# A change to a kernel

A Trainium2 kernel in raw Bass. Each change is traced through the code before it is run; then its result is given, and at the end why.

## The reference

~~~python
import numpy as np
import jax
import jax.numpy as jnp
def _softmax(x, axis=-1):
    return jax.nn.softmax(x, axis=axis)
def _gelu(x):
    return jax.nn.gelu(x, approximate=True)
def _silu(x):
    return jax.nn.silu(x)
def _sigmoid(x):
    return jax.nn.sigmoid(x)
def _layernorm(x, axis=-1, eps=1e-05):
    m = jnp.mean(x, axis=axis, keepdims=True)
    v = jnp.var(x, axis=axis, keepdims=True)
    return (x - m) / jnp.sqrt(v + eps)
def _scatter_add(tgt, idx, src, axis=0):
    return tgt.at[idx].add(src)
def _segment_sum(src, seg, n):
    return jax.ops.segment_sum(src, seg, n)
kernel_name = 'mk_adj_preln_d1_adj_r2_f6f162'
def setup_inputs(seed: int=0):
    np.random.seed(seed)
    _w = jnp.asarray
    def _rec_inputs():
        import jax
        import jax.numpy as jnp
        _gk = jax.random.key(seed)
        x = 7.22e-05 + 1 * jax.random.normal(jax.random.fold_in(_gk, 1), (1354, 512), jnp.float32)
        _a = jax.random.bernoulli(jax.random.fold_in(_gk, 2), 0.00295421, (1354, 1354))
        _a = jnp.logical_or(_a, jnp.swapaxes(_a, -1, -2))
        _a = jnp.logical_or(_a, jnp.eye(1354, dtype=bool))
        _af = _a.astype(jnp.float32)
        _d = jnp.maximum(_af.sum(-1), 1.0) ** (-0.5)
        _af = _af * _d[..., :, None] * _d[..., None, :]
        adj = _af
        return (x, adj)
    x, adj = _rec_inputs()
    def _L0_gnn_setup():
        import jax, jax.numpy as jnp
        import numpy as np
        N = 4096
        D = 512
        def adjacent_mat(adj):
            adj = adj + jnp.eye(adj.shape[0], dtype=adj.dtype)
            deg = jnp.sum(adj, axis=1)
            dinv = jnp.where(deg > 0, deg ** (-0.5), 0.0).astype(adj.dtype)
            return dinv[:, None] * adj * dinv[None, :]
        key = jax.random.key(seed)
        k1, k2 = jax.random.split(key)
        x = jax.random.normal(k1, (N, D), dtype=jnp.float32)
        Coefficient2 = 1e-08 * jnp.ones((N, N), dtype=jnp.float32)
        A = jax.random.uniform(k2, (N, N), dtype=jnp.float32)
        return {'x': x, 'Coefficient2': Coefficient2, 'A': A}
    _L0_gnn_all = _L0_gnn_setup()
    _L0_gnn_in = {k: v for k, v in _L0_gnn_all.items() if k in ()}
    del _L0_gnn_all
    return {'x': x, 'adj': adj}
def reference(x, adj):
    import jax
    import jax.numpy as jnp
    def _L0_gnn_ref(x, Coefficient2, A):
        import jax, jax.numpy as jnp
        import numpy as np
        N = 4096
        D = 512
        def adjacent_mat(adj):
            adj = adj + jnp.eye(adj.shape[0], dtype=adj.dtype)
            deg = jnp.sum(adj, axis=1)
            dinv = jnp.where(deg > 0, deg ** (-0.5), 0.0).astype(adj.dtype)
            return dinv[:, None] * adj * dinv[None, :]
        A_c = jax.lax.stop_gradient(A)
        adj = adjacent_mat((A_c + A_c.T) * 0.5)
        y = Coefficient2 @ adj
        y = y @ x
        return y
    h = jnp.maximum(_layernorm(x, axis=-1), 0.0)
    x = x + _L0_gnn_ref(h, adj, adj)
    return x
_drawn_inputs = setup_inputs
def setup_inputs(seed=0):
    import zlib
    import numpy as np
    out = dict(_drawn_inputs(seed))
    spreads = {}
    factors = {}
    for name, (base, spread) in spreads.items():
        noise = np.random.default_rng([zlib.crc32(name.encode()), seed]).standard_normal(out[name].shape)
        drawn = base * np.exp(spread * noise) if base else spread * noise
        out[name] = jnp.asarray(drawn.astype(out[name].dtype))
    for name, factor in factors.items():
        out[name] = (out[name] * factor).astype(out[name].dtype)
    return out
~~~

## The kernel

This version passes the check below. Parts that the changes do not touch are left out, as marked.

~~~python
import concourse.bass as bass
from concourse import mybir
from contextlib import ExitStack
P = 128
def graph_layer(nc: bass.Bass, x: bass.AP, A: bass.AP, AT_in: bass.AP, x_t: bass.AP, out_t: bass.AP):
    f32 = mybir.dt.float32
    f32r = mybir.dt.float32r
    ALU = mybir.AluOpType
    ACT = mybir.ActivationFunctionType
    D, N = out_t.shape
    NB = -(-N // P)
    FULL = NB - 1
    TAIL = N - FULL * P
    DUP = P - TAIL
    MIX = 3 * TAIL - P
    YROWS = A.shape[0] - NB * P
    X, Y = FULL, NB
    LO = 8
    LOC = LO * P
    HIC = N - LOC
    SECOND = [*range(LO, NB - 2), NB - 1, NB - 2]
    DB = D // P
    PIECE = 512
    PER_SLOT = 3
    HB = FULL // 2
    HALF = D // 2
    M1, M2 = slice(0, PIECE), slice(PIECE, 2 * PIECE)
    CLASSIC = 0
    P1 = CLASSIC + NB
    P2 = P1 + HB
    P6 = P2 + HB
    TAIL_11 = P6 + HB
    P7 = TAIL_11 + 1
    TAIL_2 = P7 + HB
    P4 = TAIL_2 + 1
# ... lines 36 to 38 left out
    NPIECES = P3 + HB
    BLOCK_ORDER = ((0, 1), (2,), (3, 4))
    REST_EARLY = 3 * P
    AROWS = 6
    XBUFS = 3
    SLOTS = 3
    WARM = (14, 4, 3, 2)
    BY_KIND = 6
    TAIL_SHIFT = 16
    EPS = 1e-5
    TINY = 1.1754943508222875e-38
    FIRST_CUTS = ((0, 5 * P), (5 * P, LOC), (LOC, N))
    def rows_of(b):
        return YROWS if b == Y else P
    def cols_of(i):
        return TAIL if i == NB - 1 else P
    ctx = ExitStack()
    with ctx:
        def sb(name, shape, dt):
            return ctx.enter_context(nc.sbuf_tensor(name, shape, dt))
        def sem(name):
            return ctx.enter_context(nc.semaphore(name))
        def next_offset():
            return -(-nc.sbuf_base // 32) * 32
        def at(name, shape, dt, offset):
            return nc.alloc_sbuf_tensor_at(name, shape, dt, offset=offset)
        z_at = next_offset()
        sb("zone_z", [P, NB * 2 * D], f32)
        g_at = next_offset()
        sb("zone_g", [P, NB * 2 * D], f32)
        S = at("S", [P, AROWS, N], f32, z_at)
# ... lines 70 to 72 left out
        z = at("z", [P, NB, 2, D], f32r, z_at)
        g = at("g", [P, NB, 2, D], f32r, g_at)
        x_res = at("x_res", [P, DB, N], f32, g_at)
        t_sum = at("t_sum", [P, 4, HB, HALF], f32, g_at + DB * N * 4)
        AT = sb("AT", [P, NB + 1, N], f32)
        S_hi_at = next_offset()
        sb("zone_S_hi", [P, (NB + 1) * HIC], f32)
        S_hi = at("S_hi", [P, NB + 1, HIC], f32, S_hi_at)
        t_even = sb("t_even", [P, 2, HB, HALF], f32r)
        t_odd = at("t_odd", [P, 2, HB, HALF], f32r, S_hi_at)
        p1_copy = sb("p1_copy", [P, 2, PIECE], f32)
        sb("pad", [P, 16], f32)
        ring = sb("ring", [P, SLOTS, 2, PER_SLOT * PIECE], f32r)
# ... lines 86 to 100 left out
        d_scale = sb("d_scale", [P, NB], f32)
# ... lines 102 to 104 left out
        bank = [ctx.enter_context(nc.psum_tensor(f"bank{b}", [P, D], f32)) for b in range(8)]
# ... lines 106 to 111 left out
        res_done = sem("res_done")
# ... lines 113 to 124 left out
        row_summed = sem("row_summed")
# ... lines 126 to 144 left out
        rests = sem("rests")
        chunk_used = sem("chunk_used")
        bank_done = sem("bank_done")
        z_head = sem("z_head")
        drained = sem("drained")
# ... lines 150 to 158 left out
        p1_copied = sem("p1_copied")
        p1_added = sem("p1_added")
# ... lines 161 to 163 left out
        s1_made = sem("s1_made")
        s2_made = sem("s2_made")
        s3_made = sem("s3_made")
        s4_made = sem("s4_made")
        tail_difference = sem("tail_difference")
        t1_step = sem("t1_step")
        t2_step = sem("t2_step")
        t3_step = sem("t3_step")
        t4_step = sem("t4_step")
        t_head = sem("t_head")
        t_ready = sem("t_ready")
        C_SECOND = FULL + 1
        C_THIRD = C_SECOND + len(SECOND)
        PIECES = PER_SLOT * SLOTS
        LAST_OF = {P1 - 1: (classic_done, DB), P2 - 1: (p1_done, 2), P7 - 2: (p6_done, 2), TAIL_11: (c11_done, 2),
                   TAIL_2 - 1: (p7_done, 2), P5 - 1: (c21_done, 2), TAIL_12 - 1: (p5_done, 2)}
        def wait_slot(engine, c):
            before = c - SLOTS
            if before == FULL:
                engine.wait_ge(bank_done, LO)
            elif before >= 0:
                engine.wait_ge(chunk_used, before + 1 if before < FULL else before)
        def column(c):
            i = SECOND[c - C_SECOND]
            return (i - LO) * P, cols_of(i), TAIL_SHIFT if i == NB - 1 else 0
        def piece(q):
            slot = (C_SECOND + q // PER_SLOT) % SLOTS
            at_col = q % PER_SLOT * 2 * PIECE
            both = ring.rearrange("p s t c -> p s (t c)")[:, slot, at_col:at_col + 2 * PIECE]
            return both.rearrange("p (t c) -> p t c", t=2)
        def wait_piece_free(engine, q):
            before = q - PIECES
            if before < 0:
                engine.wait_ge(chunk_used, C_SECOND + q // PER_SLOT)
            elif before in LAST_OF:
                engine.wait_ge(*LAST_OF[before])
            else:
                engine.wait_ge(piece_used, before + 1 - sum(last < before for last in LAST_OF))
        def half_of_z(k_half, f_half, part):
            return z[:, k_half * HB:(k_half + 1) * HB, part, f_half * HALF:(f_half + 1) * HALF].bitcast(f32)
        block = ctx.enter_context(nc.Block())
        @block.sync
        def _(sp):
            def fetch_x(b):
                r = rows_of(b)
                if b >= XBUFS:
                    sp.wait_ge(xr_ready, b - XBUFS + 1)
                sp.dma_start(x_in[0:r, b % XBUFS, :], x[b * P:b * P + r, :]).then_inc(load_x[b], 16)
            def fetch_second_row():
                sp.dma_start(S[:, 1, 0:LOC], A[P:2 * P, 0:LOC]).then_inc(load_row[0], 16)
                sp.dma_start(AT[:, 1, 0:LOC], AT_in[P:2 * P, 0:LOC]).then_inc(load_turned_row[0], 16)
                sp.dma_start(S[:, 1, LOC:N], A[P:2 * P, LOC:N]).then_inc(load_second_hi, 16)
                sp.dma_start(AT[:, 1, LOC:N], AT_in[P:2 * P, LOC:N]).then_inc(load_second_hi, 16)
            fetch_x(0)
            for j, (c0, c1) in enumerate(FIRST_CUTS):
                sp.dma_start(AT[:, 0, c0:c1], AT_in[0:P, c0:c1]).then_inc(load_first_turned[j], 16)
            for b in range(1, NB + 1):
                r = rows_of(b)
                fetch_x(b)
                if b >= AROWS:
                    sp.wait_ge(rests, b - AROWS + 1)
                if b == 1:
                    fetch_second_row()
                    continue
                sp.dma_start(S[0:r, b % AROWS, :], A[b * P:b * P + r, :]).then_inc(load_row[b - 1], 16)
                sp.dma_start(AT[0:r, b, :], AT_in[b * P:b * P + r, :]).then_inc(load_turned_row[b - 1], 16)
            sp.wait_ge(drained, LO + SECOND.index(NB - 1) + 1)
            sp.dma_start(z[TAIL:P, X, 0, :].bitcast(f32), rest_tail[0:DUP, :].bitcast(f32)).then_inc(tail_z_done, 16)
            sp.dma_start(z[TAIL:MIX, X, 1, :].bitcast(f32),
                         rest_tail[DUP:TAIL, :].bitcast(f32)).then_inc(tail_z_done, 16)
            sp.wait_ge(chunk_used, C_THIRD - 1)
            sp.dma_start(x_res[:, :, :], x_t.rearrange("(j p) n -> p j n", p=P)).then_inc(res_done, 16)
            def store(count, j, cols):
                sp.wait_ge(result, count)
                sp.dma_start(out_t[j * P:(j + 1) * P, cols], x_res[:, j, cols]).then_inc(out_done, 16)
            for j in range(DB):
                store(j + 1, j, slice(LOC, N))
            store(DB + 1, 0, M1)
            store(DB + 2, 1, M1)
            store(DB + 3, 0, M2)
            store(DB + 4, 1, M2)
            store(DB + 5, 2, M2)
            store(DB + 6, 3, M2)
            store(DB + 7, 2, M1)
            store(DB + 8, 3, M1)
            sp.wait_ge(out_done, (DB + 8) * 16)
        @block.gpsimd
        def _(pool):
# ... lines 252 to 256 left out
            def add_diagonal(b):
                r = rows_of(b)
                pool.wait_ge(load_row[b - 1], 16)
                if b == 1:
                    pool.wait_ge(g_head, 1)
                if b < FULL:
                    blocks, eye = S[:, b % AROWS, b * P:(b + 1) * P], eye2[:, :]
                else:
                    pool.wait_ge(tail_eyes_ready, 4)
                    blocks, eye = S[0:r, b % AROWS, FULL * P:N], (eye2_x if b == X else eye2_y)[0:r, :]
                nc.gpsimd.tensor_tensor(blocks, blocks, eye, ALU.add).then_inc(diag_added, 1)
# ... lines 268 to 277 left out
            def powers(b):
                r = rows_of(b)
                pool.wait_ge(squares_ready, b + 1)
                nc.gpsimd.tensor_scalar(base[0:r, b, 0:1], squares[0:r, b:b + 1], 1.0 / D, EPS,
                                        ALU.mult, ALU.add).then_inc(var_ready, 1)
                pool.wait_ge(var_ready, b + 1)
                pool.wait_ge(degree_ready, b + 1)
                nc.gpsimd.tensor_tensor(power[0:r, b, :], base[0:r, b, :], neg_half[0:r, :],
                                        ALU.pow).then_inc(power_ready, 1)
# ... lines 287 to 309 left out
            tail_masks()
            pool.wait_ge(eye_ready, 1)
            first_powers()
            add_diagonal(1)
            for b in range(1, NB + 1):
                powers(b)
                if b < NB:
                    add_diagonal(b + 1)
            def make_s1(k):
                nc.gpsimd.tensor_tensor(AT[:, k, M2], AT[:, k, M2], AT[:, HB + k, M2], ALU.add).then_inc(s1_made, 1)
            def make_s2(k):
                pool.wait_ge(s1_made, k + 1)
                pool.wait_ge(rests, C_THIRD + P1 + k + 1)
                nc.gpsimd.tensor_tensor(AT[:, k, M1], AT[:, k, M2], AT[:, k, M1], ALU.subtract).then_inc(s2_made, 1)
            def make_s4(k):
                pool.wait_ge(s2_made, k + 1)
                pool.wait_ge(rests, C_THIRD + P2 + k + 1)
                nc.gpsimd.tensor_tensor(AT[:, HB + k, M1], AT[:, HB + k, M1], AT[:, k, M1],
                                        ALU.subtract).then_inc(s4_made, 1)
            def make_s3(k):
                pool.wait_ge(s4_made, k + 1)
                pool.wait_ge(rests, C_THIRD + P6 + k + 1)
                nc.gpsimd.tensor_tensor(AT[:, k, M1], AT[:, HB + k, M2], AT[:, k, M1], ALU.subtract).then_inc(s3_made, 1)
            def make_t3():
                pool.wait_ge(drained, NB)
                pool.wait_ge(chunk_used, C_THIRD - 1)
                t3 = t_sum[:, 2]
                nc.gpsimd.tensor_tensor(t3, half_of_z(1, 1, 0), half_of_z(0, 1, 0), ALU.subtract).then_inc(t3_step, 1)
                pool.wait_ge(t3_step, 1)
                nc.gpsimd.tensor_tensor(t3, t3, half_of_z(1, 1, 1), ALU.add).then_inc(t3_step, 1)
                pool.wait_ge(t3_step, 2)
                nc.gpsimd.tensor_tensor(t3, t3, half_of_z(0, 1, 1), ALU.subtract).then_inc(t3_step, 1)
            def make_t4():
                pool.wait_ge(t2_step, 2)
                t4 = t_sum[:, 3]
                nc.gpsimd.tensor_tensor(t4, half_of_z(1, 0, 0), t_sum[:, 1], ALU.subtract).then_inc(t4_step, 1)
                pool.wait_ge(t4_step, 1)
                nc.gpsimd.tensor_tensor(t4, t4, half_of_z(1, 0, 1), ALU.add).then_inc(t4_step, 1)
            def add_p1(j0, cols):
                nc.gpsimd.tensor_tensor(x_res[:, j0:j0 + 2, cols], x_res[:, j0:j0 + 2, cols], p1_copy[:, :, :],
                                        ALU.add).then_inc(p1_added, 1)
            def subtract_tails():
                pool.wait_ge(rests, C_THIRD + TAIL_11 + 1)
                nc.gpsimd.tensor_tensor(AT[:, X, M1], AT[:, X, M1], AT[:, X, M2],
                                        ALU.subtract).then_inc(tail_difference, 1)
                nc.gpsimd.tensor_tensor(AT[0:MIX, Y, M1], AT[0:MIX, Y, M1], AT[0:MIX, Y, M2],
                                        ALU.subtract).then_inc(tail_difference, 1)
            pool.wait_ge(row_summed, 2 * NB + 2)
            for k in range(HB):
                make_s1(k)
            make_t3()
            for k in range(HB):
                make_s2(k)
            for k in range(HB):
                make_s4(k)
            make_t4()
            for k in range(HB):
                make_s3(k)
            pool.wait_ge(res_done, 16)
            pool.wait_ge(p1_copied, 2)
            add_p1(2, M1)
            add_p1(2, M2)
            subtract_tails()
            add_p1(0, M2)
        @block.scalar
        def _(act):
            def x_moments(b):
                r = rows_of(b)
                if b >= XBUFS:
                    act.wait_ge(g_ready, b - XBUFS + 1)
                act.wait_ge(load_x[b], 16)
                nc.scalar.activation(xr[0:r, b % XBUFS, :], x_in[0:r, b % XBUFS, :], ACT.Copy,
                                     accum_out=x_sum[0:r, b:b + 1]).then_inc(x_summed, 1)
                act.wait_ge(x_summed, b + 1)
                nc.scalar.mul(minus_mean[0:r, b:b + 1], x_sum[0:r, b:b + 1], -1.0 / D).then_inc(mean_ready, 1)
            def x_centre(b):
                r = rows_of(b)
                act.wait_ge(mean_ready, b + 1)
                nc.scalar.activation(xr[0:r, b % XBUFS, :], x_in[0:r, b % XBUFS, :], ACT.Square,
                                     bias=minus_mean[0:r, b:b + 1],
                                     accum_out=squares[0:r, b:b + 1]).then_inc(squares_ready, 1)
                act.wait_ge(squares_ready, b + 1)
                nc.scalar.activation(xr[0:r, b % XBUFS, :], x_in[0:r, b % XBUFS, :], ACT.Relu,
                                     bias=minus_mean[0:r, b:b + 1]).then_inc(xr_ready, 1)
            def head_first_row():
                act.wait_ge(first_summed, 1)
                c1 = FIRST_CUTS[0][1]
                nc.scalar.copy(ring[:, 0, 0, 0:c1], S[:, 0, 0:c1]).then_inc(first_head, 1)
                act.wait_ge(row_summed, 1)
                nc.scalar.copy(ring[:, 0, 0, c1:LOC], S[:, 0, c1:LOC]).then_inc(heads, 1)
            def head_row(k):
                wait_slot(act, k)
                act.wait_ge(row_summed, 2 * k + 1)
                nc.scalar.copy(ring[:, k % SLOTS, 0, 0:LOC], S[:, k % AROWS, 0:LOC]).then_inc(heads, 1)
            def scale_g(b):
                r = rows_of(b)
                act.wait_ge(scale_ready, b + 1)
                act.wait_ge(xr_ready, b + 1)
                w = HALF if b == 1 else D
                nc.scalar.activation(g[0:r, min(b, FULL), b - min(b, FULL), 0:w], xr[0:r, b % XBUFS, 0:w], ACT.Copy,
                                     scale=g_scale[0:r, b:b + 1]).then_inc(g_head, 1)
            def head_column(c):
                c0, cols, shift = column(c)
                wait_slot(act, c)
                v = ring[:, c % SLOTS, 0, shift:shift + NB * P].rearrange("p (k c) -> p k c", c=P)
                nc.scalar.copy(v[:, :, 0:cols], S_hi[:, 0:NB, c0:c0 + cols]).then_inc(heads, 1)
            def head_piece(q, k, cols):
                wait_piece_free(act, q)
                nc.scalar.copy(piece(q)[:, 0, 0:cols.stop - cols.start], AT[:, k, cols]).then_inc(heads, 1)
            def head_classic(k):
                head_piece(CLASSIC + k, k, slice(LOC, N))
            def head_p1(k):
                head_piece(P1 + k, k, M1)
            def head_p2(k):
                head_piece(P2 + k, HB + k, M1)
            def head_p6(k):
                act.wait_ge(s2_made, k + 1)
                head_piece(P6 + k, k, M1)
            def head_p7(k):
                act.wait_ge(s3_made, k + 1)
                head_piece(P7 + k, k, M1)
            def head_p4(k):
                head_piece(P4 + k, HB + k, M2)
            def head_p5(k):
                act.wait_ge(s1_made, k + 1)
                head_piece(P5 + k, k, M2)
            def head_p3(k):
                act.wait_ge(s4_made, k + 1)
                head_piece(P3 + k, HB + k, M1)
            def head_t(dst, t):
                nc.scalar.copy(dst[:, 0], t_sum[:, t]).then_inc(t_head, 1)
            def copy_p1():
                for j in range(2):
                    act.wait_ge(p1_done, j + 1)
                    nc.scalar.copy(p1_copy[:, j, :], bank[j][:, :]).then_inc(p1_copied, 1)
            def z_evac(i, src):
                r = cols_of(i)
                for part in (0,) if i < FULL else (0, 1):
                    nc.scalar.activation(z[0:r, i, part, :], src[0:r, :], ACT.Copy,
                                         scale=d_scale[0:r, i:i + 1]).then_inc(z_head, 1)
            for j, (c0, c1) in enumerate(FIRST_CUTS):
                act.dma_start(S[:, 0, c0:c1], A[0:P, c0:c1]).then_inc(load_first[j], 16)
# ... lines 452 to 469 left out
            scale_g(Y)
            act.wait_ge(row_summed, 2 * NB + 2)
            head_column(C_SECOND)
            head_column(C_SECOND + 1)
            act.wait_ge(rests, FULL + 1)
            act.wait_ge(g_ready, NB + 1)
            act.wait_ge(d_ready, NB)
            for i in range(LO):
                act.wait_ge(bank_done, i + 1)
                z_evac(i, bank[i])
            head_column(C_SECOND + 2)
            for s, i in enumerate(SECOND):
                act.wait_ge(chunk_used, C_SECOND + s)
                z_evac(i, bank[s])
                for k in range(s * PER_SLOT, (s + 1) * PER_SLOT):
                    head_classic(k)
            head_classic(X - 1)
            head_classic(X)
            for k in range(HB - 1):
                head_p1(k)
            act.wait_ge(t2_step, 2)
            head_t(t_even, 1)
            head_p1(HB - 1)
            for k in range(HB):
                head_p2(k)
            act.wait_ge(t3_step, 3)
            head_t(t_odd, 2)
            for k in range(HB - 1):
                head_p6(k)
            copy_p1()
# ... lines 500 to 503 left out
            head_piece(TAIL_2, X, M2)
            head_p4(0)
            head_p4(1)
            act.wait_ge(t4_step, 2)
            act.wait_ge(p6_done, 2)
            head_t(t_even, 3)
            for k in range(2, HB):
                head_p4(k)
            head_p5(0)
            head_p5(1)
            head_p5(2)
            act.wait_ge(t1_step, 3)
            act.wait_ge(p7_done, 2)
            head_t(t_odd, 0)
            head_p5(3)
            head_p5(4)
            act.wait_ge(tail_difference, 2)
            head_piece(TAIL_12, X, M1)
            for k in range(HB):
                head_p3(k)
        @block.vector
        def _(dve):
            def add_first_rows():
                dve.wait_ge(load_first[0], 16)
                dve.wait_ge(eye_ready, 1)
                nc.vector.tensor_tensor(S[:, 0, 0:P], S[:, 0, 0:P], eye2[:, :], ALU.add).then_inc(first_diag_added, 1)
                dve.wait_ge(first_diag_added, 1)
                for j, signal in enumerate((first_summed, row_summed)):
# ... lines 532 to 567 left out
            def scales(b):
                r = rows_of(b)
                dve.wait_ge(power_ready, b + 1)
                dve.wait_ge(positive_ready, b + 1)
                nc.vector.tensor_scalar(g_scale[0:r, b:b + 1], power[0:r, b, 1:2], positive[0:r, b:b + 1],
                                        power[0:r, b, 0:1], ALU.mult, ALU.mult).then_inc(scale_ready, 1)
            def first_g_factor():
                dve.wait_ge(first_rstd_ready, 1)
                dve.wait_ge(positive_ready, 1)
                nc.vector.tensor_tensor(first_factor[:, :], power[:, 0, 0:1], positive[:, 0:1],
                                        ALU.mult).then_inc(first_factor_ready, 1)
            def head_of_first_g():
                dve.wait_ge(xr_ready, 1)
                dve.wait_ge(first_factor_ready, 1)
                dve.wait_ge(power_ready, 1)
                nc.vector.tensor_scalar(g[:, 0, 0, :], xr[:, 0, :], power[:, 0, 1:2], first_factor[:, :],
                                        ALU.mult, ALU.mult).then_inc(g_head, 1)
            def right_of_second_g():
                dve.wait_ge(xr_ready, 2)
                dve.wait_ge(scale_ready, 2)
                nc.vector.tensor_scalar(g[:, 1, 0, HALF:D], xr[:, 1, HALF:D], g_scale[:, 1:2], None,
                                        ALU.mult).then_inc(second_g_right, 1)
            def rest_first_row(c0, c1, signal):
                nc.vector.tensor_tensor(ring[:, 0, 1, c0:c1], S[:, 0, c0:c1], ring[:, 0, 0, c0:c1].bitcast(f32),
                                        ALU.subtract).then_inc(signal, 1)
            def z_scale(b):
                nc.vector.tensor_tensor(d_scale[:, b:b + 1], power[:, b, 1:2], positive[:, b:b + 1],
                                        ALU.mult).then_inc(d_ready, 1)
            def rest_row(k):
                dve.wait_ge(heads, k + 1)
                nc.vector.tensor_tensor(ring[:, k % SLOTS, 1, 0:LOC], S[:, k % AROWS, 0:LOC],
                                        ring[:, k % SLOTS, 0, 0:LOC].bitcast(f32), ALU.subtract).then_inc(rests, 1)
            def mixed_tail(dst, head, source):
                return nc.vector.scalar_tensor_tensor(out=dst, in0=head, scalar=minus_rests[0:MIX, :], in1=source,
                                                      op0=ALU.mult, op1=ALU.add)
            def rest_tail_row():
                dve.wait_ge(heads, X + 1)
                dve.wait_ge(masks_ready, 3)
                mixed_tail(ring[0:MIX, X % SLOTS, 1, 0:LOC], ring[0:MIX, X % SLOTS, 0, 0:LOC].bitcast(f32),
                           S[0:MIX, Y % AROWS, 0:LOC]).then_inc(rests, 1)
# ... lines 608 to 627 left out
            def rest_column(c):
                c0, cols, shift = column(c)
                dve.wait_ge(heads, c + 1)
                v = ring[:, c % SLOTS, :, shift:shift + NB * P].rearrange("p t (k c) -> p t k c", c=P)
                nc.vector.tensor_tensor(v[:, 1, 0:FULL, 0:cols], S_hi[:, 0:FULL, c0:c0 + cols],
                                        v[:, 0, 0:FULL, 0:cols].bitcast(f32), ALU.subtract)
                mixed_tail(v[0:MIX, 1, FULL, 0:cols], v[0:MIX, 0, FULL, 0:cols].bitcast(f32),
                           S_hi[0:MIX, Y, c0:c0 + cols]).then_inc(rests, 1)
            def rest_piece(q, k, cols):
                both, w = piece(q), cols.stop - cols.start
                dve.wait_ge(heads, C_THIRD + q + 1)
                nc.vector.tensor_tensor(both[:, 1, 0:w], AT[:, k, cols], both[:, 0, 0:w].bitcast(f32),
                                        ALU.subtract).then_inc(rests, 1)
            def rest_tail_piece(q, cols):
                both, w = piece(q), cols.stop - cols.start
                dve.wait_ge(heads, C_THIRD + q + 1)
                mixed_tail(both[0:MIX, 1, 0:w], both[0:MIX, 0, 0:w].bitcast(f32), AT[0:MIX, Y, cols]).then_inc(rests, 1)
            def rest_classic(k):
                rest_piece(CLASSIC + k, k, slice(LOC, N))
            def rest_t(dst, t, count):
                dve.wait_ge(t_head, count)
                nc.vector.tensor_tensor(dst[:, 1], t_sum[:, t], dst[:, 0].bitcast(f32), ALU.subtract).then_inc(t_ready, 1)
            def add_bank(src, j, cols, signal):
                return nc.vector.tensor_tensor(x_res[:, j, cols], x_res[:, j, cols], src, ALU.add).then_inc(signal, 1)
            def z_rest(i, src, so_far):
                r = cols_of(i)
                dst = z[0:r, i, 1, :] if i < FULL else rest_tail[0:r, :]
                dve.wait_ge(z_head, so_far)
                nc.vector.scalar_tensor_tensor(out=dst, in0=src[0:r, :], scalar=d_scale[0:r, i:i + 1],
                                               in1=z[0:r, i, 0, :].bitcast(f32), op0=ALU.mult,
                                               op1=ALU.subtract).then_inc(drained, 1)
            nc.vector.memset(g[:, FULL, 0, :].bitcast(f32), 1.0).then_inc(warm_ready, 1)
            add_first_rows()
# ... lines 661 to 693 left out
            dve.wait_ge(d_ready, NB)
            for i in range(LO):
                z_rest(i, bank[i], i + 1)
            rest_column(C_SECOND + 2)
            so_far = LO
            for s, i in enumerate(SECOND):
                so_far += 1 if i < FULL else 2
                z_rest(i, bank[s], so_far)
                for k in range(s * PER_SLOT, (s + 1) * PER_SLOT):
                    rest_classic(k)
            dve.wait_ge(chunk_used, C_THIRD - 1)
            t1, t2 = t_sum[:, 0], t_sum[:, 1]
            rest_classic(X - 1)
            nc.vector.tensor_tensor(t1, half_of_z(0, 1, 0), half_of_z(0, 0, 0), ALU.subtract).then_inc(t1_step, 1)
            rest_tail_piece(CLASSIC + X, slice(LOC, N))
            dve.wait_ge(t1_step, 1)
            nc.vector.tensor_tensor(t1, t1, half_of_z(0, 1, 1), ALU.add).then_inc(t1_step, 1)
            rest_piece(P1, 0, M1)
            dve.wait_ge(t1_step, 2)
            nc.vector.tensor_tensor(t1, t1, half_of_z(0, 0, 1), ALU.subtract).then_inc(t1_step, 1)
            rest_piece(P1 + 1, 1, M1)
            dve.wait_ge(t1_step, 3)
            nc.vector.tensor_tensor(t2, half_of_z(1, 1, 0), t1, ALU.subtract).then_inc(t2_step, 1)
            rest_piece(P1 + 2, 2, M1)
            dve.wait_ge(t2_step, 1)
            nc.vector.tensor_tensor(t2, t2, half_of_z(1, 1, 1), ALU.add).then_inc(t2_step, 1)
            rest_piece(P1 + 3, 3, M1)
            rest_piece(P1 + 4, 4, M1)
            rest_t(t_even, 1, 1)
            rest_piece(P2, HB, M1)
            rest_piece(P2 + 1, HB + 1, M1)
            rest_piece(P2 + 2, HB + 2, M1)
            dve.wait_ge(res_done, 16)
            for j in range(DB):
                dve.wait_ge(classic_done, j + 1)
                add_bank(bank[4 + j][:, 0:HIC], j, slice(LOC, N), result)
            rest_piece(P2 + 3, HB + 3, M1)
            rest_piece(P2 + 4, HB + 4, M1)
            rest_t(t_odd, 2, 2)
            for k in range(HB):
                rest_piece(P6 + k, k, M1)
            rest_tail_piece(TAIL_11, M1)
            for k in range(HB):
                rest_piece(P7 + k, k, M1)
            rest_tail_piece(TAIL_2, M2)
            rest_piece(P4, HB, M2)
            for j in range(2):
                dve.wait_ge(p6_done, j + 1)
                dve.wait_ge(p1_added, 1)
                add_bank(bank[2 + j][:, :], 2 + j, M1, p6_added)
            rest_piece(P4 + 1, HB + 1, M2)
            for j in range(2):
                dve.wait_ge(c11_done, j + 1)
                add_bank(bank[j][:, :], j, M1, result)
            rest_t(t_even, 3, 3)
            for k in range(2, HB):
                rest_piece(P4 + k, HB + k, M2)
            rest_piece(P5, 0, M2)
            rest_piece(P5 + 1, 1, M2)
            for j in range(2):
                dve.wait_ge(p7_done, j + 1)
                dve.wait_ge(p1_added, 2)
                add_bank(bank[2 + j][:, :], 2 + j, M2, p7_added)
            rest_piece(P5 + 2, 2, M2)
            rest_t(t_odd, 0, 4)
            rest_piece(P5 + 3, 3, M2)
            rest_piece(P5 + 4, 4, M2)
            rest_tail_piece(TAIL_12, M1)
            rest_piece(P3, HB, M1)
            rest_piece(P3 + 1, HB + 1, M1)
            for j in range(2):
                dve.wait_ge(c21_done, j + 1)
                dve.wait_ge(p1_added, 3)
                add_bank(bank[2 + j][:, :], j, M2, result)
            for k in range(2, HB):
# ... lines 769 to 778 left out
        def _(pe):
            def product(dst, c, at_col, m, rhs, r, parts, first, final):
                stationary = ring[0:r, c % SLOTS, parts[0], at_col:at_col + m]
                return nc.tensor.matmul(dst, stationary, rhs[0:r, parts[1], :], start=first, stop=final)
# ... lines 783 to 802 left out
            def tail_step():
                pe.wait_ge(rests, X + 1)
                pe.wait_ge(g_ready, NB + 1)
                for half in (range(LO // 2), range(LO // 2, LO)):
                    for i in half:
                        product(bank[i][:, :], X, i * P, P, g[:, FULL], P, (0, 0), False, False)
                    for i in half:
                        product(bank[i][:, :], X, i * P, P, g[:, FULL], MIX, (1, 1), False,
                                True).then_inc(bank_done, 1)
            def second(c, dst, m):
                pe.wait_ge(rests, c + 1)
                shift = column(c)[2]
                for k in range(NB):
                    ways = ((0, 0), (0, 1), (1, 0)) if k < FULL else ((0, 0), (1, 1))
                    for parts in ways:
                        last = product(dst, c, shift + k * P, m, g[:, k], MIX if parts == (1, 1) else P, parts,
                                       k == 0 and parts == (0, 0), k == FULL and parts == ways[-1])
                last.then_inc(chunk_used, 1)
            def with_full_block(dst, q, w, stationary, first, final, reopened=False):
                moving = piece(q)
                for parts in ((0, 0), (0, 1), (1, 0)):
                    last = nc.tensor.matmul(dst, stationary(parts[0]), moving[:, parts[1], 0:w],
                                            start=first and parts == (0, 0), stop=final and parts == (1, 0),
                                            skip_group_check=reopened)
                return last
            def with_tail(dst, q, w, j, first, final, reopened=False):
                both = piece(q)
                nc.tensor.matmul(dst, z[:, X, 0, j * P:(j + 1) * P], both[:, 0, 0:w], start=first, stop=False,
                                 skip_group_check=reopened)
                return nc.tensor.matmul(dst, z[0:MIX, X, 1, j * P:(j + 1) * P], both[0:MIX, 1, 0:w], start=False,
                                        stop=final, skip_group_check=reopened)
            def wait_piece(q):
                pe.wait_ge(rests, C_THIRD + q + 1)
            def strassen(at_bank, q0, of_z, opens, done, free=None):
                for ks in BLOCK_ORDER:
                    wait_piece(q0 + ks[-1])
                    for j in range(2):
                        if free is not None and ks[0] == 0:
                            pe.wait_ge(free, j + 1)
                        for k in ks:
# ... lines 843 to 850 left out
                            elif j == 1:
                                last.then_inc(piece_used, 1)
            def of_z(k_half, f_half):
                return lambda k, j, part: z[:, k_half * HB + k, part, f_half * HALF + j * P:f_half * HALF + (j + 1) * P]
            def of_t(t):
                return lambda k, j, part: t[:, part, k, j * P:(j + 1) * P]
            for ready, count in zip((warm_ready, row_summed, degree_ready, power_ready), WARM):
                pe.wait_ge(ready, 1)
                for _ in range(count):
                    nc.tensor.matmul(bank[LO - 1][:, :], g[:, FULL, 0, 0:P], g[:, FULL, 0, :], start=True, stop=True)
            for k in range(FULL):
                step(k)
            tail_step()
            for s, i in enumerate(SECOND):
                pe.wait_ge(drained, s + 1)
                second(C_SECOND + s, bank[s][0:cols_of(i), :], cols_of(i))
            pe.wait_ge(drained, LO)
            for k in range(NB):
                wait_piece(CLASSIC + k)
                if k == LO:
                    pe.wait_ge(drained, LO + 1)
                if k == FULL - 1:
                    pe.wait_ge(drained, NB)
                if k == FULL:
                    pe.wait_ge(tail_z_done, 32)
                for j in range(DB):
                    dst = bank[4 + j][:, 0:HIC]
                    if k == FULL:
                        with_tail(dst, CLASSIC + k, HIC, j, False, True).then_inc(classic_done, 1)
                        continue
                    last = with_full_block(dst, CLASSIC + k, HIC,
# ... lines 882 to 885 left out
            strassen(0, P2, of_z(1, 0), False, None, free=p1_copied)
            pe.wait_ge(t_ready, 1)
            strassen(2, P6, of_t(t_even), True, p6_done)
            wait_piece(TAIL_11)
# ... lines 890 to 910 left out
def kernel(x, adj):
# ... lines 912 to 922 left out
    def blocks(a):
        return np.ascontiguousarray(np.pad(a[order], ((0, -len(order) % 32), (0, 0))))
    arrays, args = {}, []
    for name, a in (("x", blocks(x)), ("adj", blocks(adj)), ("adj_t", blocks(adj.T)),
                    ("x_t", np.ascontiguousarray(x.T))):
        arrays[f"in_{name}_dram"] = a
        args.append(nc.dram_tensor(f"in_{name}_dram", a.shape, mybir.dt.from_np(a.dtype), kind="ExternalInput").ap())
    args.append(nc.dram_tensor("out_t_dram", (x.shape[1], n), mybir.dt.float32, kind="ExternalOutput").ap())
# ... lines 931 to 934 left out
~~~

## The check

Each version is built for the chip and then run in the instruction-level simulator with its race detector on. The run must end, and the outputs must be finite and agree with the reference within bounds. A version can fail by a data race, a semaphore race, a deadlock, NaN or inf, wrong values, a read of memory that it has not written, or a refusal by the build. The simulator fills memory that was never written with NaN and refuses most reads of bytes that still belong to an earlier tile.

## Change 1, to the kernel above

~~~diff
--- before.py
+++ after.py
@@ -73,13 +73,14 @@
         z = at("z", [P, NB, 2, D], f32r, z_at)
         g = at("g", [P, NB, 2, D], f32r, g_at)
         x_res = at("x_res", [P, DB, N], f32, g_at)
-        t_sum = at("t_sum", [P, 4, HB, HALF], f32, g_at + DB * N * 4)
+        t_even = at("t_even", [P, 2, HB, HALF], f32r, g_at + DB * N * 4)
+        t_odd = at("t_odd", [P, 2, HB, HALF], f32r, g_at + (DB * N + 2 * HB * HALF) * 4)
         AT = sb("AT", [P, NB + 1, N], f32)
         S_hi_at = next_offset()
         sb("zone_S_hi", [P, (NB + 1) * HIC], f32)
         S_hi = at("S_hi", [P, NB + 1, HIC], f32, S_hi_at)
-        t_even = sb("t_even", [P, 2, HB, HALF], f32r)
-        t_odd = at("t_odd", [P, 2, HB, HALF], f32r, S_hi_at)
+        t13 = sb("t13", [P, 2, HB, HALF], f32)
+        t24 = at("t24", [P, 2, HB, HALF], f32, S_hi_at)
         p1_copy = sb("p1_copy", [P, 2, PIECE], f32)
         sb("pad", [P, 16], f32)
         ring = sb("ring", [P, SLOTS, 2, PER_SLOT * PIECE], f32r)
@@ -166,10 +167,11 @@
         s3_made = sem("s3_made")
         s4_made = sem("s4_made")
         tail_difference = sem("tail_difference")
-        t1_step = sem("t1_step")
-        t2_step = sem("t2_step")
-        t3_step = sem("t3_step")
-        t4_step = sem("t4_step")
+        z_copied = sem("z_copied")
+        t1_made = sem("t1_made")
+        t2_made = sem("t2_made")
+        t3_made = sem("t3_made")
+        t4_made = sem("t4_made")
         t_head = sem("t_head")
         t_ready = sem("t_ready")
         C_SECOND = FULL + 1
@@ -199,8 +201,6 @@
                 engine.wait_ge(*LAST_OF[before])
             else:
                 engine.wait_ge(piece_used, before + 1 - sum(last < before for last in LAST_OF))
-        def half_of_z(k_half, f_half, part):
-            return z[:, k_half * HB:(k_half + 1) * HB, part, f_half * HALF:(f_half + 1) * HALF].bitcast(f32)
         block = ctx.enter_context(nc.Block())
         @block.sync
         def _(sp):
@@ -315,62 +315,6 @@
                 powers(b)
                 if b < NB:
                     add_diagonal(b + 1)
-            def make_s1(k):
-                nc.gpsimd.tensor_tensor(AT[:, k, M2], AT[:, k, M2], AT[:, HB + k, M2], ALU.add).then_inc(s1_made, 1)
-            def make_s2(k):
-                pool.wait_ge(s1_made, k + 1)
-                pool.wait_ge(rests, C_THIRD + P1 + k + 1)
-                nc.gpsimd.tensor_tensor(AT[:, k, M1], AT[:, k, M2], AT[:, k, M1], ALU.subtract).then_inc(s2_made, 1)
-            def make_s4(k):
-                pool.wait_ge(s2_made, k + 1)
-                pool.wait_ge(rests, C_THIRD + P2 + k + 1)
-                nc.gpsimd.tensor_tensor(AT[:, HB + k, M1], AT[:, HB + k, M1], AT[:, k, M1],
-                                        ALU.subtract).then_inc(s4_made, 1)
-            def make_s3(k):
-                pool.wait_ge(s4_made, k + 1)
-                pool.wait_ge(rests, C_THIRD + P6 + k + 1)
-                nc.gpsimd.tensor_tensor(AT[:, k, M1], AT[:, HB + k, M2], AT[:, k, M1], ALU.subtract).then_inc(s3_made, 1)
-            def make_t3():
-                pool.wait_ge(drained, NB)
-                pool.wait_ge(chunk_used, C_THIRD - 1)
-                t3 = t_sum[:, 2]
-                nc.gpsimd.tensor_tensor(t3, half_of_z(1, 1, 0), half_of_z(0, 1, 0), ALU.subtract).then_inc(t3_step, 1)
-                pool.wait_ge(t3_step, 1)
-                nc.gpsimd.tensor_tensor(t3, t3, half_of_z(1, 1, 1), ALU.add).then_inc(t3_step, 1)
-                pool.wait_ge(t3_step, 2)
-                nc.gpsimd.tensor_tensor(t3, t3, half_of_z(0, 1, 1), ALU.subtract).then_inc(t3_step, 1)
-            def make_t4():
-                pool.wait_ge(t2_step, 2)
-                t4 = t_sum[:, 3]
-                nc.gpsimd.tensor_tensor(t4, half_of_z(1, 0, 0), t_sum[:, 1], ALU.subtract).then_inc(t4_step, 1)
-                pool.wait_ge(t4_step, 1)
-                nc.gpsimd.tensor_tensor(t4, t4, half_of_z(1, 0, 1), ALU.add).then_inc(t4_step, 1)
-            def add_p1(j0, cols):
-                nc.gpsimd.tensor_tensor(x_res[:, j0:j0 + 2, cols], x_res[:, j0:j0 + 2, cols], p1_copy[:, :, :],
-                                        ALU.add).then_inc(p1_added, 1)
-            def subtract_tails():
-                pool.wait_ge(rests, C_THIRD + TAIL_11 + 1)
-                nc.gpsimd.tensor_tensor(AT[:, X, M1], AT[:, X, M1], AT[:, X, M2],
-                                        ALU.subtract).then_inc(tail_difference, 1)
-                nc.gpsimd.tensor_tensor(AT[0:MIX, Y, M1], AT[0:MIX, Y, M1], AT[0:MIX, Y, M2],
-                                        ALU.subtract).then_inc(tail_difference, 1)
-            pool.wait_ge(row_summed, 2 * NB + 2)
-            for k in range(HB):
-                make_s1(k)
-            make_t3()
-            for k in range(HB):
-                make_s2(k)
-            for k in range(HB):
-                make_s4(k)
-            make_t4()
-            for k in range(HB):
-                make_s3(k)
-            pool.wait_ge(res_done, 16)
-            pool.wait_ge(p1_copied, 2)
-            add_p1(2, M1)
-            add_p1(2, M2)
-            subtract_tails()
-            add_p1(0, M2)
         @block.scalar
         def _(act):
             def x_moments(b):
@@ -436,8 +380,11 @@
             def head_p3(k):
                 act.wait_ge(s4_made, k + 1)
                 head_piece(P3 + k, HB + k, M1)
-            def head_t(dst, t):
-                nc.scalar.copy(dst[:, 0], t_sum[:, t]).then_inc(t_head, 1)
+            def copy_z(i, src):
+                nc.scalar.activation(t13[:, :, i, :], src.rearrange("p (h c) -> p h c", h=2), ACT.Copy,
+                                     scale=d_scale[:, i:i + 1]).then_inc(z_copied, 1)
+            def head_t(dst, source):
+                nc.scalar.copy(dst[:, 0], source).then_inc(t_head, 1)
             def copy_p1():
                 for j in range(2):
                     act.wait_ge(p1_done, j + 1)
@@ -477,6 +424,8 @@
             for i in range(LO):
                 act.wait_ge(bank_done, i + 1)
                 z_evac(i, bank[i])
+                if i < HB:
+                    copy_z(i, bank[i])
             head_column(C_SECOND + 2)
             for s, i in enumerate(SECOND):
                 act.wait_ge(chunk_used, C_SECOND + s)
@@ -487,13 +436,14 @@
             head_classic(X)
             for k in range(HB - 1):
                 head_p1(k)
-            act.wait_ge(t2_step, 2)
-            head_t(t_even, 1)
+            act.wait_ge(chunk_used, C_THIRD - 1)
+            act.wait_ge(t2_made, HB)
+            head_t(t_even, t24[:, 0])
             head_p1(HB - 1)
             for k in range(HB):
                 head_p2(k)
-            act.wait_ge(t3_step, 3)
-            head_t(t_odd, 2)
+            act.wait_ge(t3_made, HB)
+            head_t(t_odd, t13[:, 1])
             for k in range(HB - 1):
                 head_p6(k)
             copy_p1()
@@ -504,17 +454,16 @@
             head_piece(TAIL_2, X, M2)
             head_p4(0)
             head_p4(1)
-            act.wait_ge(t4_step, 2)
+            act.wait_ge(t4_made, HB)
             act.wait_ge(p6_done, 2)
-            head_t(t_even, 3)
+            head_t(t_even, t24[:, 1])
             for k in range(2, HB):
                 head_p4(k)
             head_p5(0)
             head_p5(1)
             head_p5(2)
-            act.wait_ge(t1_step, 3)
             act.wait_ge(p7_done, 2)
-            head_t(t_odd, 0)
+            head_t(t_odd, t13[:, 0])
             head_p5(3)
             head_p5(4)
             act.wait_ge(tail_difference, 2)
@@ -644,9 +593,47 @@
                 mixed_tail(both[0:MIX, 1, 0:w], both[0:MIX, 0, 0:w].bitcast(f32), AT[0:MIX, Y, cols]).then_inc(rests, 1)
             def rest_classic(k):
                 rest_piece(CLASSIC + k, k, slice(LOC, N))
-            def rest_t(dst, t, count):
+            def less_half(out, src, f_half, i, other, signal):
+                nc.vector.scalar_tensor_tensor(out=out, in0=src[:, f_half * HALF:(f_half + 1) * HALF],
+                                               scalar=d_scale[:, i:i + 1], in1=other, op0=ALU.mult,
+                                               op1=ALU.subtract).then_inc(signal, 1)
+            def make_t1(k, src):
+                dve.wait_ge(z_copied, k + 1)
+                less_half(t13[:, 0, k, :], src, 1, k, t13[:, 0, k, :], t1_made)
+            def make_t234(k, src):
+                i = HB + k
+                dve.wait_ge(t1_made, k + 1)
+                less_half(t24[:, 0, k, :], src, 1, i, t13[:, 0, k, :], t2_made)
+                less_half(t13[:, 1, k, :], src, 1, i, t13[:, 1, k, :], t3_made)
+                dve.wait_ge(t2_made, k + 1)
+                less_half(t24[:, 1, k, :], src, 0, i, t24[:, 0, k, :], t4_made)
+            def rest_t(dst, source, count):
                 dve.wait_ge(t_head, count)
-                nc.vector.tensor_tensor(dst[:, 1], t_sum[:, t], dst[:, 0].bitcast(f32), ALU.subtract).then_inc(t_ready, 1)
+                nc.vector.tensor_tensor(dst[:, 1], source, dst[:, 0].bitcast(f32), ALU.subtract).then_inc(t_ready, 1)
+            def make_s1(k):
+                nc.vector.tensor_tensor(AT[:, k, M2], AT[:, k, M2], AT[:, HB + k, M2], ALU.add).then_inc(s1_made, 1)
+            def make_s2(k):
+                dve.wait_ge(s1_made, k + 1)
+                dve.wait_ge(rests, C_THIRD + P1 + k + 1)
+                nc.vector.tensor_tensor(AT[:, k, M1], AT[:, k, M2], AT[:, k, M1], ALU.subtract).then_inc(s2_made, 1)
+            def make_s4(k):
+                dve.wait_ge(s2_made, k + 1)
+                dve.wait_ge(rests, C_THIRD + P2 + k + 1)
+                nc.vector.tensor_tensor(AT[:, HB + k, M1], AT[:, HB + k, M1], AT[:, k, M1],
+                                        ALU.subtract).then_inc(s4_made, 1)
+            def make_s3(k):
+                dve.wait_ge(s4_made, k + 1)
+                dve.wait_ge(rests, C_THIRD + P6 + k + 1)
+                nc.vector.tensor_tensor(AT[:, k, M1], AT[:, HB + k, M2], AT[:, k, M1], ALU.subtract).then_inc(s3_made, 1)
+            def add_p1(j0, cols):
+                nc.vector.tensor_tensor(x_res[:, j0:j0 + 2, cols], x_res[:, j0:j0 + 2, cols], p1_copy[:, :, :],
+                                        ALU.add).then_inc(p1_added, 1)
+            def subtract_tails():
+                dve.wait_ge(rests, C_THIRD + TAIL_11 + 1)
+                nc.vector.tensor_tensor(AT[:, X, M1], AT[:, X, M1], AT[:, X, M2],
+                                        ALU.subtract).then_inc(tail_difference, 1)
+                nc.vector.tensor_tensor(AT[0:MIX, Y, M1], AT[0:MIX, Y, M1], AT[0:MIX, Y, M2],
+                                        ALU.subtract).then_inc(tail_difference, 1)
             def add_bank(src, j, cols, signal):
                 return nc.vector.tensor_tensor(x_res[:, j, cols], x_res[:, j, cols], src, ALU.add).then_inc(signal, 1)
             def z_rest(i, src, so_far):
@@ -694,46 +681,52 @@
             dve.wait_ge(d_ready, NB)
             for i in range(LO):
                 z_rest(i, bank[i], i + 1)
+                if i < HB:
+                    make_t1(i, bank[i])
             rest_column(C_SECOND + 2)
+            dve.wait_ge(rests, C_THIRD)
+            for i in range(HB, LO):
+                make_t234(i - HB, bank[i])
             so_far = LO
             for s, i in enumerate(SECOND):
                 so_far += 1 if i < FULL else 2
                 z_rest(i, bank[s], so_far)
+                if i < FULL:
+                    make_t234(i - HB, bank[s])
                 for k in range(s * PER_SLOT, (s + 1) * PER_SLOT):
                     rest_classic(k)
-            dve.wait_ge(chunk_used, C_THIRD - 1)
-            t1, t2 = t_sum[:, 0], t_sum[:, 1]
+            for k in range(HB):
+                make_s1(k)
             rest_classic(X - 1)
-            nc.vector.tensor_tensor(t1, half_of_z(0, 1, 0), half_of_z(0, 0, 0), ALU.subtract).then_inc(t1_step, 1)
             rest_tail_piece(CLASSIC + X, slice(LOC, N))
-            dve.wait_ge(t1_step, 1)
-            nc.vector.tensor_tensor(t1, t1, half_of_z(0, 1, 1), ALU.add).then_inc(t1_step, 1)
-            rest_piece(P1, 0, M1)
-            dve.wait_ge(t1_step, 2)
-            nc.vector.tensor_tensor(t1, t1, half_of_z(0, 0, 1), ALU.subtract).then_inc(t1_step, 1)
-            rest_piece(P1 + 1, 1, M1)
-            dve.wait_ge(t1_step, 3)
-            nc.vector.tensor_tensor(t2, half_of_z(1, 1, 0), t1, ALU.subtract).then_inc(t2_step, 1)
-            rest_piece(P1 + 2, 2, M1)
-            dve.wait_ge(t2_step, 1)
-            nc.vector.tensor_tensor(t2, t2, half_of_z(1, 1, 1), ALU.add).then_inc(t2_step, 1)
-            rest_piece(P1 + 3, 3, M1)
+            for k in range(HB - 1):
+                rest_piece(P1 + k, k, M1)
+                make_s2(k)
+            rest_t(t_even, t24[:, 0], 1)
             rest_piece(P1 + 4, 4, M1)
-            rest_t(t_even, 1, 1)
-            rest_piece(P2, HB, M1)
-            rest_piece(P2 + 1, HB + 1, M1)
-            rest_piece(P2 + 2, HB + 2, M1)
+            make_s2(4)
+            for k in range(3):
+                rest_piece(P2 + k, HB + k, M1)
+                make_s4(k)
             dve.wait_ge(res_done, 16)
             for j in range(DB):
                 dve.wait_ge(classic_done, j + 1)
                 add_bank(bank[4 + j][:, 0:HIC], j, slice(LOC, N), result)
-            rest_piece(P2 + 3, HB + 3, M1)
-            rest_piece(P2 + 4, HB + 4, M1)
-            rest_t(t_odd, 2, 2)
+            for k in range(3, HB):
+                rest_piece(P2 + k, HB + k, M1)
+                make_s4(k)
+            rest_t(t_odd, t13[:, 1], 2)
             for k in range(HB):
                 rest_piece(P6 + k, k, M1)
+                make_s3(k)
+            dve.wait_ge(p1_copied, 2)
+            add_p1(2, M1)
             rest_tail_piece(TAIL_11, M1)
-            for k in range(HB):
+            rest_piece(P7, 0, M1)
+            rest_piece(P7 + 1, 1, M1)
+            add_p1(2, M2)
+            subtract_tails()
+            for k in range(2, HB):
                 rest_piece(P7 + k, k, M1)
             rest_tail_piece(TAIL_2, M2)
             rest_piece(P4, HB, M2)
@@ -745,9 +738,11 @@
             for j in range(2):
                 dve.wait_ge(c11_done, j + 1)
                 add_bank(bank[j][:, :], j, M1, result)
-            rest_t(t_even, 3, 3)
-            for k in range(2, HB):
-                rest_piece(P4 + k, HB + k, M2)
+            rest_piece(P4 + 2, HB + 2, M2)
+            rest_t(t_even, t24[:, 1], 3)
+            add_p1(0, M2)
+            rest_piece(P4 + 3, HB + 3, M2)
+            rest_piece(P4 + 4, HB + 4, M2)
             rest_piece(P5, 0, M2)
             rest_piece(P5 + 1, 1, M2)
             for j in range(2):
@@ -755,7 +750,7 @@
                 dve.wait_ge(p1_added, 2)
                 add_bank(bank[2 + j][:, :], 2 + j, M2, p7_added)
             rest_piece(P5 + 2, 2, M2)
-            rest_t(t_odd, 0, 4)
+            rest_t(t_odd, t13[:, 0], 4)
             rest_piece(P5 + 3, 3, M2)
             rest_piece(P5 + 4, 4, M2)
             rest_tail_piece(TAIL_12, M1)
@@ -863,8 +858,11 @@
             tail_step()
             for s, i in enumerate(SECOND):
                 pe.wait_ge(drained, s + 1)
+                pe.wait_ge(t1_made, s + 1)
                 second(C_SECOND + s, bank[s][0:cols_of(i), :], cols_of(i))
             pe.wait_ge(drained, LO)
+            pe.wait_ge(t1_made, HB)
+            pe.wait_ge(t4_made, LO - HB)
             for k in range(NB):
                 wait_piece(CLASSIC + k)
                 if k == LO:
@@ -873,6 +871,7 @@
                     pe.wait_ge(drained, NB)
                 if k == FULL:
                     pe.wait_ge(tail_z_done, 32)
+                    pe.wait_ge(t4_made, HB)
                 for j in range(DB):
                     dst = bank[4 + j][:, 0:HIC]
                     if k == FULL:
~~~

### Trace

1. Hunks in order.
 - Buffers: `t_even` and `t_odd` move into the g zone at +21664 and +31904. `t_sum` goes. `t13` takes the old `t_even` allocation and `t24` sits at `S_hi_at`.
 - Semaphores: `z_copied` and `t1_made`..`t4_made` replace the four step semaphores. `half_of_z` goes.
 - Pool: s, t, p1 and tail work is removed.
 - Scalar: `copy_z` reads banks 0..4 into `t13`. `head_t` takes a source, with new waits.
 - Vector: `less_half`, `make_t1`, `make_t234`, s1..s4, `add_p1` and `subtract_tails` are added, and the order of the work around the pieces changes.
 - PE: waits on `t1_made` and `t4_made` are added.

2. Constants. N=1354 and D=512 give NB=11, FULL=10, TAIL=74, MIX=94, LOC=1024, HIC=330. SECOND=[8,10,9], HB=5, HALF=256, C_SECOND=11, C_THIRD=14. Pieces: P1=11, P2=16, P6=21, TAIL_11=26, P7=27, TAIL_2=32, P4=33.

3. Space. The g zone holds 11·1024·4 = 45056 bytes. `x_res` takes 21664 and the two t buffers take 10240 each, ending at 42144. `S_hi` is 12·330·4 = 15840 bytes and `t24` needs 10240. `t13` has the size of the old `t_even`, so the total is unchanged. Everything fits.

4. Does anything live still occupy the new homes? `g` is read by PE until `second` ends, giving chunk_used 10+3 = 13. ACT now has `act.wait_ge(chunk_used, C_THIRD - 1)` before the first `head_t`. DVE writes the second part only after `t_head`, so it follows that wait. `t24` overwrites `S_hi`: the last readers are head_column(13) and rest_column(13). DVE waits `rests` 14 before make_t234, and rest_column itself waited for heads 14. Closed by those waits.

5. Arithmetic of the sums. copy_z(i) puts the left half of z in `t13[:,0,i]` and the right half in `t13[:,1,i]`. t1 = right − left. t2 = z(1,1) − t1. t3 = z(1,1) − z(0,1). t4 = z(1,0) − t2. The removed steps gave the same four, through part 0 plus part 1. Rows 0..9 have all 128 partitions. Each `less_half` has one PSUM tensor input and one SBUF tensor input, both f32, which is legal.

6. Vector hazards. make_t234(k) waits `t1_made` k+1, then writes t2 and t3, then waits `t2_made` k+1 before t4. First trip: k=0, i=5, bank 5. Middle: k=3, i=8, bank[0] at s=0. Last: k=4, i=9, bank[2] at s=2. At s=1, i=10 is skipped by `if i < FULL`. t1_made has reached 5 by then. `t13[:,1,k]` was written by ACT, and DVE saw `z_copied` k+1 in make_t1. All ordered.

7. Does PE overwrite a bank still being read? `second` on bank s waits `t1_made` s+1, which follows copy_z(s), z_rest(s) and make_t1(s). Classic products go to banks 4..7. PE waits t1_made 5 for bank 4, and t4_made 3 for banks 5..7. For banks 0 and 2, t4_made 5 is waited at k == FULL before the later products. The VectorE queue is strict FIFO, and each t4 follows a wait on its t2. Nothing is left open against PE writes.

8. Removed Pool waits: row_summed 24, drained 11, chunk_used 13, res_done and p1_copied 2. make_s1 on DVE has no row_summed wait. It follows rest_classic(0..8), whose `heads` waits come after ACT's `act.wait_ge(row_summed, 2 * NB + 2)`, so the AT rows are ordered before it. The t values no longer read z. DVE keeps its res_done wait ahead of every `add_p1`, and the p1_copied wait stands before the first.

9. s chain. make_s2(0) needs rests 14+11+1=26, which rest_piece(11) gives. make_s4(k) follows rest_piece(16+k). make_s3(k) follows rest_piece(21+k), by which time head_p6(k) has read AT[:,k,M1]. subtract_tails needs rests 41, given by TAIL_11. ACT waits tail_difference 2 before TAIL_12. No overwritten reader appears.

10. Could the new DVE order hang? DVE takes t_even after P1+3, and ACT issues head_t before head_p1(4). At the p1_copied wait, copy_p1 depends on PE's P1 products, whose rests are done. At P4+2, ACT's head of piece 35 looks back to 26 and waits `c11_done` 2. PE reaches that without t_ready 3, judging by LAST_OF; the exact PE lines are left out. DVE then takes t_even after P4+2, while ACT made head_t earlier. No cycle in the printed lines. Lines 500 to 503 are left out.

11. x_res order. add_p1(2,M1) precedes the p6 banks, guarded by p1_added 1. add_p1(2,M2) precedes p7, guarded by 2. add_p1(0,M2) precedes c21, guarded by 3. Each store still follows its `result` count.

12. Neighbours of the new ACT instruction. ACT runs `z_evac(i, bank[i])`, whose last act is `.then_inc(z_head, 1)`, and immediately `copy_z(i, bank[i])`. DVE runs `z_rest(i, bank[i], i + 1)`, which waits only `z_head` >= i+1. Question: what separates copy_z(0) from z_rest(0)? With z_head at 1, DVE starts reading bank[0] on all 128 partitions, while ACT's next instruction reads bank[0] on the same partitions. `z_copied` is waited in make_t1(0), after z_rest(0) has been issued. ACT does not wait for `drained`.

13. The same for later trips. At i=2, z_head 3 releases z_rest(2) just as copy_z(2) begins. At i=4 (z_head 5) the pattern is identical. From i=5 there is no copy_z. Before the change, each bank had only z_evac and then z_rest, ordered by z_head.

14. Is read against read harmless? The values of both reads are the same bytes, so no ordinary data hazard exists. However, the Trainium skill's PSUM page says that ScalarE and VectorE on one bank and quadrant at once collide, reads against reads included, with an error and mostly wrong read data. It asks for a semaphore by bank and quadrant. No semaphore stands between these two accesses, and the handoff makes overlap the normal schedule. The check counts a PSUM bank conflict as a data race.

15. Weighing. Space, algebra, s chain, PE reuse and progress all close. The one unclosed place is bank[0..4], read by ACT in `copy_z` and by DVE in `z_rest` together, first at i=0. The remaining doubt is whether the detector reports two reads of one bank. The forecast is a PSUM bank conflict at the first copy_z.

Verdict before the run: it fails with a data race (chance of passing: 40 in 100).

### Result

The version failed with a data race.

~~~text
PsumBankConflict: PSUM bank conflict (core 0): DVE READ(bank0) and the earlier Activation READ(bank0) both use PSUM bank 0, partitions 0-31, and nothing orders them: the earlier instruction is Activation instruction #78 and engine DVE is only synchronized with Activation instructions through #77.
Prior Instruction I-450 : ACT Activation out=[dt.float32@t13_set:[[2560, 128], [1280, 2], [1, 256]]] in=[dt.float32@bank0_set:[[512, 128], [1, 512]], 0, dt.float32@d_scale_set:[[11, 128], [1, 1]], 0] func=ActivationFunctionType.Copy  update:S[z_copied]++1
Current Instruction I-834 : DVE TensorScalarPtr wait:S[z_head]>=1 out=[dt.float32r@z_52_set+512:[[11264, 128], [1, 512]]] in=[dt.float32@bank0_set:[[512, 128], [1, 512]], dt.float32@d_scale_set:[[11, 128], [1, 1]], dt.float32@z_52_set:[[11264, 128], [1, 512]]] op0=AluOpType.mult reverse0=False op1=AluOpType.subtract reverse1=False apply_transpose=False is_tensor_scalar_addr=False is_scalar_tensor_tensor=True is_tensor_tensor_scan=False negate_second_output=False  update:S[drained]++1
~~~

## Trying a fix

Steps 12 to 14 found it: I-450 is copy_z(0), Activation #78, reading bank0; I-834 is z_rest(0), released by z_head>=1, so DVE knows Activation only through #77. A repair can make z_rest wait for z_copied i+1 on banks 0 to 4, since the wait in make_t1 comes one instruction too late.

~~~diff
--- before.py
+++ after.py
@@ -681,4 +681,6 @@
             dve.wait_ge(d_ready, NB)
             for i in range(LO):
+                if i < HB:
+                    dve.wait_ge(z_copied, i + 1)
                 z_rest(i, bank[i], i + 1)
                 if i < HB:
~~~

Each z_rest(i) with i below HB now starts after copy_z(i), and make_t1(i) follows it on DVE, so no ACT read of banks 0 to 4 meets a DVE read. ACT reaches copy_z(i) from bank_done and z_evac without waiting for DVE, so the new wait closes no cycle. Counts run to 5, which five copies supply. The remaining risk is a later fault in the moved Pool work or beside the left-out lines; the printed orders look closed. Chance of passing: 77 in 100.

The patched version passed the check.

The run confirms that the added wait closes the bank conflict, and that nothing behind it fails the check; the patched version was not run on a chip. The patch cures the fault and gives up only the overlap of `z_rest(i)` with `copy_z(i)`, which was the fault. The forecast's "without waiting for DVE" holds only inside the loop: before it, ACT waits for `rests` and `d_ready`, which DVE increments.

## Why change 1 failed

The rule is the Trainium skill's PSUM page's: order two engines on one bank and quadrant, reads against reads included. That page measured status 1004 and mostly wrong read data on trn2, so overlapping reads here would harm a chip run. Before the change, `z_evac` was the only ACT reader of these banks in this loop, and its increment of `z_head` released DVE after that read.

The trace in hindsight. The forecast was right. Steps 12 to 14 decided it. The result settles the doubt in step 15: the checker does report two reads of one bank. Step 10 rested partly on left-out PE lines and `LAST_OF`; the patched version ran to its end, as that step expected.

To carry over. When a change adds a second read of a PSUM bank on one engine, check that every access of another engine to the same bank and quadrant is ordered before or after that read, even where both engines only read.
